# A change to a kernel

A Trainium2 kernel in raw Bass. Each change is traced through the code before it is run; then its result is given, and at the end why.

## The inputs

From the reference program:

~~~python
kernel_name = 'mk_recurrent_d1_jaxref_r4_e6d03b'
_drawn_inputs = setup_inputs
def setup_inputs(seed: int=0):
    np.random.seed(seed)
    _w = jnp.asarray
    def _L0_attn_setup():
        import jax, jax.numpy as jnp
        import numpy as np
        B, S, D = (8, 512, 256)
        key = jax.random.key(seed)
        k1, k2, k3, k4 = jax.random.split(key, 4)
        x = jax.random.normal(k1, (B, S, D), dtype=jnp.float32)
        W0 = jax.random.normal(k2, (D, D), dtype=jnp.float32) / jnp.sqrt(jnp.float32(D))
        Wkv = jax.random.normal(k3, (2 * D, D), dtype=jnp.float32) / jnp.sqrt(jnp.float32(D))
        bkv = jax.random.normal(k4, (2 * D,), dtype=jnp.float32) * 0.01
        eta = jnp.float32(0.1)
        return {'x': x, 'W0': W0, 'Wkv': Wkv, 'bkv': bkv, 'eta': eta}
    _L0_attn_in = _L0_attn_setup()
    def _L0_ffn_setup():
        import jax, jax.numpy as jnp
        import numpy as np
        HIDDEN = 256
        NUM_EXPERTS = 16
        TOP_K = 6
        EPS = 1e-10
        key = jax.random.key(seed)
        k1, k2, k3, k4 = jax.random.split(key, 4)
        tokens = jax.random.normal(k1, (4, 512, HIDDEN), dtype=jnp.float32)
        bound = 1.0 / np.sqrt(HIDDEN)
        router_w = jax.random.uniform(k2, (NUM_EXPERTS, HIDDEN), jnp.float32, -bound, bound)
        router_b = jax.random.uniform(k3, (NUM_EXPERTS,), jnp.float32, -bound, bound)
        expert_w = jax.random.normal(k4, (NUM_EXPERTS, HIDDEN, HIDDEN), dtype=jnp.float32) / np.sqrt(HIDDEN)
        return {'tokens': tokens, 'router_w': router_w, 'router_b': router_b, 'expert_w': expert_w}
    _L0_ffn_in = _L0_ffn_setup()
    _d = {'L0_attn_x': _L0_attn_in['x'], 'L0_attn_W0': _L0_attn_in['W0'], 'L0_attn_Wkv': _L0_attn_in['Wkv'], 'L0_attn_bkv': _L0_attn_in['bkv'], 'L0_attn_eta': _L0_attn_in['eta'], 'L0_ffn_router_w': _L0_ffn_in['router_w'], 'L0_ffn_router_b': _L0_ffn_in['router_b'], 'L0_ffn_expert_w': _L0_ffn_in['expert_w']}
    _x0 = _d['L0_attn_x']
    _d['L0_attn_x'] = jax.random.normal(jax.random.fold_in(jax.random.key(seed), 1), (8, 1024, 256), dtype=_x0.dtype)
    del _x0
    return _d
def setup_inputs(seed=0):
    import zlib
    import numpy as np
    out = dict(_drawn_inputs(seed))
    spreads = {}
    factors = {'L0_attn_bkv': 200.0}
    for name, (base, spread) in spreads.items():
        noise = np.random.default_rng([zlib.crc32(name.encode()), seed]).standard_normal(out[name].shape)
        drawn = base * np.exp(spread * noise) if base else spread * noise
        out[name] = jnp.asarray(drawn.astype(out[name].dtype))
    for name, factor in factors.items():
        out[name] = (out[name] * factor).astype(out[name].dtype)
    return out
~~~

## The kernel

This version passes the check below. Parts that the changes do not touch are left out, as marked.

~~~python
import concourse.bass as bass
from concourse import mybir
from contextlib import ExitStack
FP32 = mybir.dt.float32
FP16 = mybir.dt.float16
INT32 = mybir.dt.int32
ALU = mybir.AluOpType
ACT = mybir.ActivationFunctionType
AX = mybir.AxisListType
ABSMAX = bass.bass_isa.ReduceOp.max
P = 128
BATCH, STEPS, D = 8, 1024, 256
CHUNK_STEPS = P // BATCH
CHUNKS = STEPS // CHUNK_STEPS
HALVES = D // P
EXPERTS, TOP_K = 16, 6
GROUPS = EXPERTS // 2
EXPERT_BANKS = 4
LN_EPS, EPS = 1e-5, 1e-10
VR = D + EXPERTS
X_SCALE = 256.0
W_TOP = 1024.0
W_LOTS = 4
LOT = EXPERTS // W_LOTS
FIRST, LAST = 2, 4
ACT_GROUPS = (1, 5)
DVE_GROUPS = tuple(g for g in range(GROUPS) if g not in ACT_GROUPS)
ZS = 2 * len(DVE_GROUPS)
PS = 2 * len(ACT_GROUPS)
MAGIC = 0x5F3759DF
def program(nc, x_in, w0t_in, wvr_in, expert_in, b_in, rb_in, eta_in, out):
    ctx = ExitStack()
    with ctx:
        def sb(name, shape, dt=FP32):
            return ctx.enter_context(nc.sbuf_tensor(name, shape, dt))
        def pb(name, shape):
            return ctx.enter_context(nc.psum_tensor(name, shape, FP32))
        def sem(name):
            return ctx.enter_context(nc.semaphore(name))
        x_all = sb("x_all", [P, CHUNKS, D])
        w_raw = sb("w_raw", [P, HALVES, EXPERTS, D])
        w_hi = sb("w_hi", [P, HALVES, EXPERTS, D], FP16)
        w_lo = sb("w_lo", [P, HALVES, EXPERTS, D], FP16)
        vr_raw = sb("vr_raw", [P, HALVES, VR])
        vr_hi = sb("vr_hi", [P, HALVES, VR], FP16)
        vr_lo = sb("vr_lo", [P, HALVES, VR], FP16)
        state = sb("state", [P, HALVES, D])
# ... lines 48 to 50 left out
        neg_c = sb("neg_c", [P, 1])
        ident = sb("ident", [P, P])
        ones = sb("ones", [P, 1])
        lower = sb("lower", [P, P])
        upper = sb("upper", [P, P])
        absmax = sb("absmax", [P, 2 + W_LOTS])
        allmax = sb("allmax", [P, 2 + W_LOTS])
        power = sb("power", [P, 2 + W_LOTS])
        rpower = sb("rpower", [P, 2 + W_LOTS])
        scale = sb("scale", [P, 2 + W_LOTS])
        unscale = sb("unscale", [P, 2 + W_LOTS])
        un_e = sb("un_e", [P, EXPERTS])
# ... lines 63 to 75 left out
        xn = sb("xn", [P, 2, D])
# ... lines 77 to 86 left out
        s2 = sb("s2", [P, P])
        s1 = sb("s1", [P, P])
        s0 = sb("s0", [P, P])
        txt = sb("txt", [P, HALVES, P])
        neg_t1 = sb("neg_t1", [P, 1])
        err = sb("err", [P, 2, D])
        v = sb("v", [P, 2, D])
# ... lines 94 to 125 left out
        mem_bank = pb("mem_bank", [P, 512])
# ... lines 127 to 129 left out
        vr_loaded = sem("vr_loaded")
        w_loaded = [sem(f"w_loaded{n}") for n in range(W_LOTS)]
        stored = sem("stored")
        const_ready = sem("const_ready")
        mask_scaled = sem("mask_scaled")
        max_ready = sem("max_ready")
        allmax_ready = sem("allmax_ready")
        scale_ready = sem("scale_ready")
        hi_ready = sem("hi_ready")
        lo_ready = sem("lo_ready")
        setup_step = sem("setup_step")
        setup_pool = sem("setup_pool")
        state_ready = sem("state_ready")
        stat_step = sem("stat_step")
        newton = sem("newton")
        xn_ready = sem("xn_ready")
        transposed = sem("transposed")
# ... lines 147 to 168 left out
        tx_ready = sem("tx_ready")
        err_done = sem("err_done")
        err_ready = sem("err_ready")
        grad_done = sem("grad_done")
# ... lines 173 to 183 left out
        ROUTE, STAT, NEWTON = 15, 5, 13
        def past(k, n):
            return not isinstance(k, int) or k >= n
# ... lines 187 to 194 left out
        def exists(k):
            return not isinstance(k, int) or k < CHUNKS
# ... lines 197 to 208 left out
        def _(pool):
# ... lines 210 to 232 left out
            def newton_steps(k, r):
                pool.wait_ge(stat_step, STAT * (k + 1))
                base = NEWTON * k
                nc.gpsimd.tensor_tensor(nvh[:, r, :], vare[:, r, :], neg_half[:], ALU.mult).then_inc(newton, 1)
                for n in range(3):
                    guess, a, b, c = rs[n][:, r, :], nt_a[:, r, n:n + 1], nt_b[:, r, n:n + 1], nt_c[:, r, n:n + 1]
                    nc.gpsimd.tensor_tensor(a, guess, guess, ALU.mult).then_inc(newton, 1)
                    pool.wait_ge(newton, base + (4 * n + 2))
                    nc.gpsimd.tensor_tensor(b, a, nvh[:, r, :], ALU.mult).then_inc(newton, 1)
                    pool.wait_ge(newton, base + (4 * n + 3))
                    nc.gpsimd.tensor_tensor(c, b, three_halves[:], ALU.add).then_inc(newton, 1)
                    pool.wait_ge(newton, base + (4 * n + 4))
                    if n == 2 and past(k, 2):
                        pool.wait_ge(xn_ready, k - 1)
                    nc.gpsimd.tensor_tensor(rs[n + 1][:, r, :], guess, c, ALU.mult).then_inc(newton, 1)
                    if n < 2:
                        pool.wait_ge(newton, base + (4 * n + 5))
            pool.wait_ge(const_ready, 7)
            newton_steps(0, 0)
            newton_steps(1, 1)
            for n in range(2 + W_LOTS):
                pool.wait_ge(max_ready, n + 1)
                nc.gpsimd.partition_all_reduce(allmax[:, n:n + 1], absmax[:, n:n + 1], P,
                                               ABSMAX).then_inc(allmax_ready, 1)
            newton_steps(2, 0)
            def z_total(k, r):
                pool.wait_ge(z_step, ZS * (k + 1))
                nc.gpsimd.tensor_tensor(zeo[:], zacc[:, r, 0, :], zacc[:, r, 1, :], ALU.add).then_inc(z_sum, 1)
                pool.wait_ge(part_sum, 3 * (k + 1))
                pool.wait_ge(z_sum, 2 * k + 1)
                if past(k, 2):
                    pool.wait_ge(th_ready, k - 1)
                nc.gpsimd.tensor_tensor(z[:, r, :], zeo[:], parts[:], ALU.add).then_inc(z_sum, 1)
            def silu_of(k, r):
                pool.wait_ge(th_ready, k + 1)
                nc.gpsimd.tensor_tensor(zt[:], z[:, r, :], th[:, r, :], ALU.mult).then_inc(zt_ready, 1)
                pool.wait_ge(zt_ready, k + 1)
                if past(k, 2):
                    pool.wait_ge(sg_ready, k - 1)
                nc.gpsimd.tensor_tensor(silu2[:, r, :], z[:, r, :], zt[:], ALU.add).then_inc(silu_ready, 1)
            def result(k, r):
                pool.wait_ge(sg_ready, k + 1)
                nc.gpsimd.tensor_tensor(x_all[:, k, :], sg[:, r, :], x_all[:, k, :],
                                        ALU.add).then_inc(out_ready, 1)
            def body(k, r):
                if past(k, 1):
                    z_total(k - 1, 1 - r)
                pool.wait_ge(err_ready, k + 1)
                pool.wait_ge(v_ready, k + 1)
                if past(k, 2):
                    pool.wait_ge(sg_ready, k - 1)
                nc.gpsimd.tensor_tensor(y[:, r, :], err[:, r, :], v[:, r, :], ALU.add).then_inc(y_ready, 1)
                if past(k, 1):
                    silu_of(k - 1, 1 - r)
                pool.wait_ge(part_step, PS * k + 2)
                if past(k, 1):
                    pool.wait_ge(part_sum, 3 * k)
                nc.gpsimd.tensor_tensor(psum01[:], part[:, r, 0, :], part[:, r, 1, :],
                                        ALU.add).then_inc(part_sum, 1)
                if past(k, 1):
                    result(k - 1, 1 - r)
                if exists(k + 3):
                    newton_steps(k + 3, 1 - r)
                pool.wait_ge(part_step, PS * k + 4)
                nc.gpsimd.tensor_tensor(psum23[:], part[:, r, 2, :], part[:, r, 3, :],
                                        ALU.add).then_inc(part_sum, 1)
                pool.wait_ge(part_sum, 3 * k + 2)
                if past(k, 1):
                    pool.wait_ge(z_sum, 2 * k)
                nc.gpsimd.tensor_tensor(parts[:], psum01[:], psum23[:], ALU.add).then_inc(part_sum, 1)
# ... lines 303 to 308 left out
        def _(act):
# ... lines 310 to 317 left out
            def transposed_parts(k, r):
                act.wait_ge(transposed, k + 1)
                if past(k, 2):
                    act.wait_ge(group_done[EXPERT_BANKS - 1], 2 * (k - 1))
                nc.scalar.activation(xt_hi[:, r, :, :], t_bank[:, :, 0:P], ACT.Copy,
                                     scale=X_SCALE).then_inc(xh_ready, 1)
                if past(k, 1):
                    act.wait_ge(gram_done, k)
                nc.scalar.activation(xt[:], t_bank[:, :, 0:P], ACT.Copy).then_inc(xt_ready, 1)
            def tx_out(k, r):
                act.wait_ge(tx_done, k + 1)
                if past(k, 1):
                    act.wait_ge(err_ready, k)
                nc.scalar.activation(txt[:], mem_bank[:, 0:D].rearrange("p (h t) -> p h t", h=HALVES), ACT.Copy)
                nc.scalar.activation(neg_t1[:], mem_bank[:, D:D + 1], ACT.Copy, scale=-1.0).then_inc(tx_ready, 1)
            def group(k, r, n):
                g = ACT_GROUPS[n]
                bank = g % EXPERT_BANKS
                act.wait_ge(group_done[bank], 2 * k + (g // EXPERT_BANKS + 1))
                if n == 0:
                    act.wait_ge(route, ROUTE * (k + 1))
                    if past(k, 2):
                        act.wait_ge(part_sum, 3 * (k - 1))
                for j in range(2):
                    e = 2 * g + j
                    nc.scalar.activation(part[:, r, 2 * n + j, :], e_bank[bank][:, j * D:(j + 1) * D], ACT.Copy,
                                         scale=gate[:, r, e:e + 1]).then_inc(part_step, 1)
            def squares(k):
                act.wait_ge(p2_done, k + 1)
                nc.scalar.activation(n2[:, 0:P - 16], inv_bank[:, 0, 0:P - 16], ACT.Copy)
                nc.scalar.activation(n2t[:, 16:P], inv_bank[:, 1, 16:P], ACT.Copy).then_inc(n2_ready, 1)
            def fourths(k):
                act.wait_ge(p4_done, k + 1)
                nc.scalar.activation(n4[:, 0:P - 32], inv_bank[:, 0, 0:P - 32], ACT.Copy)
                nc.scalar.activation(n4t[:, 64:P], inv_bank[:, 1, 64:P], ACT.Copy).then_inc(n4_ready, 1)
            def exponent(k, r):
                act.wait_ge(route, ROUTE * k + 3)
                nc.scalar.activation(ex[:, r, 0:EXPERTS], logit[:, r, :], ACT.Exp, bias=neg_max[:, r, :],
                                     accum_out=ex_sum[:, r, :]).then_inc(ex_ready, 1)
            def tanh_of(k, r):
                act.wait_ge(z_sum, 2 * (k + 1))
                if past(k, 2):
                    act.wait_ge(silu_ready, k - 1)
                nc.scalar.activation(th[:, r, :], z[:, r, :], ACT.Tanh, scale=0.5).then_inc(th_ready, 1)
            act.wait_ge(vr_loaded, 16)
            act.wait_ge(scale_ready, 2)
            nc.scalar.activation(vr_hi[:, :, 0:D], vr_raw[:, :, 0:D], ACT.Copy, scale=scale[:, 0:1]).then_inc(hi_ready, 1)
            nc.scalar.activation(vr_hi[:, :, D:VR], vr_raw[:, :, D:VR], ACT.Copy,
                                 scale=scale[:, 1:2]).then_inc(hi_ready, 1)
            act.wait_ge(const_ready, 15)
            transposed_parts(0, 0)
            squares(0)
            exponent(0, 0)
            fourths(0)
            for n in range(W_LOTS):
                act.wait_ge(scale_ready, 3 + n)
                act.wait_ge(w_loaded[n], 16)
                lot = slice(n * LOT, (n + 1) * LOT)
                for h in range(HALVES):
                    last = nc.scalar.activation(w_hi[:, h, lot, :], w_raw[:, h, lot, :], ACT.Copy,
                                                scale=scale[:, 2 + n:3 + n])
                last.then_inc(hi_ready, 1)
            def body(k, r):
                if exists(k + 1):
                    transposed_parts(k + 1, 1 - r)
                tx_out(k, r)
                if past(k, 1):
                    tanh_of(k - 1, 1 - r)
                group(k, r, 0)
                if exists(k + 1):
                    squares(k + 1)
                    exponent(k + 1, 1 - r)
                    fourths(k + 1)
                group(k, r, 1)
            in_loop(act, body)
            last = CHUNKS - 1
            tanh_of(last, last % 2)
        @block.vector
        def _(dve):
            def stats_waits(k):
                dve.wait_ge(x_loaded, 16 * (k + 1))
            def stats_first(k, r):
                nc.vector.bn_stats(stats[:, r, :], x_all[:, k, :]).then_inc(stat_step, 1)
            def stats_second_waits(k):
                if past(k, 2):
                    dve.wait_ge(xn_ready, k - 1)
                dve.wait_ge(stat_step, STAT * k + 1)
            def stats_second(k, r):
                nc.vector.bn_aggr(mv[:, r, :], stats[:, r, :]).then_inc(stat_step, 1)
# ... lines 407 to 416 left out
            def stats_of(k, r):
                stats_waits(k)
                stats_first(k, r)
                stats_second_waits(k)
                stats_second(k, r)
                guess_of(k, r)
            def normalize(k, r):
                dve.wait_ge(newton, NEWTON * (k + 1))
                if past(k, 2):
                    dve.wait_ge(grad_done, k - 1)
                nc.vector.tensor_scalar(xn[:, r, :], x_all[:, k, :], mv[:, r, 0:1], rs[3][:, r, :],
                                        ALU.subtract, ALU.mult).then_inc(xn_ready, 1)
            def largest(n, src):
                nc.vector.tensor_reduce(absmax[:, n:n + 1], src, AX.XY if len(src.shape) == 3 else AX.XYZ, ALU.max,
                                        apply_absolute_value=True).then_inc(max_ready, 1)
            steps = [0]
            def link(ins):
                steps[0] += 1
                ins.then_inc(setup_step, 1)
                dve.wait_ge(setup_step, steps[0])
            def scale_of(n):
                dve.wait_ge(allmax_ready, n + 1)
                c = slice(n, n + 1)
                link(nc.vector.tensor_scalar(power[:, c], allmax[:, c], 2.0 ** -20, None, ALU.max))
                link(nc.vector.tensor_scalar(power[:, c].bitcast(INT32), power[:, c].bitcast(INT32), 0x7F800000, None,
                                             ALU.bitwise_and))
                link(nc.vector.reciprocal(rpower[:, c], power[:, c]))
                nc.vector.tensor_scalar(unscale[:, c], power[:, c], 1.0 / (W_TOP * X_SCALE), None, ALU.mult)
                link(nc.vector.tensor_scalar(scale[:, c], rpower[:, c], W_TOP, None, ALU.mult))
                nc.vector.tensor_copy(scale[:, c], scale[:, c]).then_inc(scale_ready, 1)
            def low_parts(k, r):
                dve.wait_ge(xh_ready, k + 1)
                if past(k, 1):
                    dve.wait_ge(group_done[EXPERT_BANKS - 1], 2 * (k - 1)) if past(k, 2) else None
                dve.wait_ge(xt_ready, k + 1)
                nc.vector.scalar_tensor_tensor(out=xt_lo[:, r, :, :], in0=t_bank[:, :, 0:P], scalar=X_SCALE,
                                               in1=xt_hi[:, r, :, :], op0=ALU.mult,
                                               op1=ALU.subtract).then_inc(xl_ready, 1)
            def gram_out(k):
                dve.wait_ge(gram_done, k + 1)
# ... lines 457 to 466 left out
            def top_logit_waits(k):
                dve.wait_ge(route, ROUTE * k + 1)
            def top_logit(k, r):
                base = ROUTE * k
                nc.vector.max(top_l[:, r, :], logit[:, r, :]).then_inc(route, 1)
                dve.wait_ge(route, base + 2)
                nc.vector.tensor_scalar(neg_max[:, r, :], top_l[:, r, 0:1], -1.0, None, ALU.mult).then_inc(route, 1)
# ... lines 474 to 485 left out
            def gates_norm(k, r):
                base = ROUTE * k
                dve.wait_ge(route, base + 8)
                nc.vector.tensor_tensor(denom[:, r, :], ex_eps[:, r, :], sel_sum[:, r, :], ALU.add).then_inc(route, 1)
                dve.wait_ge(route, base + 9)
                nc.vector.reciprocal(rdenom[:, r, :], denom[:, r, :]).then_inc(route, 1)
                dve.wait_ge(route, base + 10)
                nc.vector.tensor_scalar(acc[:, r, :], sel_sum[:, r, :], rdenom[:, r, :], EPS, ALU.mult,
                                        ALU.max).then_inc(route, 1)
                nc.vector.tensor_scalar(eps_term[:, r, :], sel_sum[:, r, :], rdenom[:, r, :], EPS, ALU.mult,
                                        ALU.mult).then_inc(route, 1)
            def gates_scaled(k, r):
# ... lines 498 to 505 left out
                nc.vector.scalar_tensor_tensor(out=gate[:, r, :], in0=sel[:, r, :], scalar=factor[:, r, :],
                                               in1=un_e[:], op0=ALU.mult, op1=ALU.mult).then_inc(route, 1)
            def identity_plus_eighth(k):
                dve.wait_ge(p8_done, k + 1)
                nc.vector.tensor_tensor(s3[:, 64:P], inv_bank[:, 0, 64:P], ident[:, 64:P], ALU.add).then_inc(s3_ready, 1)
            def add_product(k, done, dst, src, first, op, ready):
                dve.wait_ge(done, k + 1)
                nc.vector.tensor_tensor(dst[:, first:P], src[:, first:P], inv_bank[:, 0, first:P], op).then_inc(ready, 1)
            def err_out(k, r):
                dve.wait_ge(err_done, k + 1)
                dve.wait_ge(tx_ready, k + 1)
                if past(k, 2):
                    dve.wait_ge(y_ready, k - 1)
                nc.vector.scalar_tensor_tensor(out=err[:, r, :], in0=b_row[:], scalar=neg_t1[:], in1=mem_bank[:, 0:D],
                                               op0=ALU.mult, op1=ALU.add).then_inc(err_ready, 1)
            def update(k):
                dve.wait_ge(grad_done, k + 1)
                flat = state[:].rearrange("p h e -> p (h e)")
                nc.vector.scalar_tensor_tensor(out=flat, in0=mem_bank[:], scalar=neg_c[:], in1=flat,
                                               op0=ALU.mult, op1=ALU.add).then_inc(state_ready, 1)
            def group(k, r, n):
                g = DVE_GROUPS[n]
                bank = g % EXPERT_BANKS
                base = ZS * k
                dve.wait_ge(group_done[bank], 2 * k + (g // EXPERT_BANKS + 1))
                if n == 0:
                    dve.wait_ge(route, ROUTE * (k + 1))
                    if past(k, 2):
                        dve.wait_ge(z_sum, 2 * (k - 1))
                for j in range(2):
                    e = 2 * g + j
                    src = e_bank[bank][:, j * D:(j + 1) * D]
                    if n == 0:
                        nc.vector.tensor_scalar(zacc[:, r, j, :], src, gate[:, r, e:e + 1],
                                                None if j else eps_term[:, r, :], ALU.mult,
                                                ALU.bypass if j else ALU.add).then_inc(z_step, 1)
                    else:
                        dve.wait_ge(z_step, base + (2 * n + j - 1))
                        nc.vector.scalar_tensor_tensor(out=zacc[:, r, j, :], in0=src, scalar=gate[:, r, e:e + 1],
                                                       in1=zacc[:, r, j, :], op0=ALU.mult,
                                                       op1=ALU.add).then_inc(z_step, 1)
            def gated(k, r):
                dve.wait_ge(silu_ready, k + 1)
                dve.wait_ge(y_ready, k + 1)
                if past(k, 2):
                    dve.wait_ge(out_ready, k - 1)
                nc.vector.scalar_tensor_tensor(out=sg[:, r, :], in0=silu2[:, r, :], scalar=half_unq[:],
                                               in1=y[:, r, :], op0=ALU.mult, op1=ALU.mult).then_inc(sg_ready, 1)
            for k in range(2):
                stats_of(k, k)
            for k in range(2):
                normalize(k, k)
            dve.wait_ge(vr_loaded, 16)
            largest(0, vr_raw[:, :, 0:D])
            largest(1, vr_raw[:, :, D:VR])
            dve.wait_ge(small_loaded, 64)
            link(nc.vector.tensor_scalar(neg_c[:], eta[:], -2.0 / (BATCH * D), None, ALU.mult))
            dve.wait_ge(const_ready, 3)
            c_pos = power[:, 2:3]
            link(nc.vector.tensor_scalar(c_pos, neg_c[:], -1.0, None, ALU.mult))
            nc.vector.tensor_scalar(lower[:], lower[:], c_pos, None, ALU.mult).then_inc(mask_scaled, 1)
            nc.vector.tensor_scalar(upper[:], upper[:], c_pos, None, ALU.mult).then_inc(mask_scaled, 1)
            link(nc.vector.tensor_tensor(state[:], state[:], vr_raw[:, :, 0:D], ALU.subtract))
            scale_of(0)
            scale_of(1)
            for n, c in ((0, slice(0, D)), (1, slice(D, VR))):
                dve.wait_ge(hi_ready, n + 1)
                nc.vector.scalar_tensor_tensor(out=vr_lo[:, :, c], in0=vr_raw[:, :, c], scalar=scale[:, n:n + 1],
                                               in1=vr_hi[:, :, c], op0=ALU.mult, op1=ALU.subtract).then_inc(lo_ready, 1)
            link(nc.vector.tensor_scalar(q[:], scale[:, 0:1], X_SCALE, None, ALU.mult))
            nc.vector.tensor_scalar(half_unq[:], unscale[:, 0:1], 0.5, None, ALU.mult)
            nc.vector.tensor_scalar(b_row[:], b_row[:], q[:], None, ALU.mult).then_inc(setup_step, 1)
            steps[0] += 1
            nc.vector.tensor_scalar(state[:], state[:], q[:], None, ALU.mult).then_inc(state_ready, 1)
            dve.wait_ge(setup_step, steps[0])
            dve.wait_ge(mask_scaled, 2)
            dve.wait_ge(const_ready, 15)
            low_parts(0, 0)
            logits_out(0, 0)
            top_logit_waits(0)
            gram_out(0)
            top_logit(0, 0)
            dve.wait_ge(w_loaded[0], 16)
            largest(2, w_raw[:, :, 0:LOT, :])
            identity_plus_eighth(0)
            add_product(0, s2_done, s2, s3, 32, ALU.add, s2_ready)
            add_product(0, s1_done, s1, s2, 16, ALU.add, s1_ready)
            add_product(0, s0_done, s0, s1, 8, ALU.subtract, s0_ready)
            stats_of(2, 0)
            for n in range(W_LOTS):
                lot = slice(n * LOT, (n + 1) * LOT)
                scale_of(2 + n)
                if n + 1 < W_LOTS:
                    dve.wait_ge(w_loaded[n + 1], 16)
                    largest(3 + n, w_raw[:, :, (n + 1) * LOT:(n + 2) * LOT, :])
                for e in range(n * LOT, (n + 1) * LOT):
                    nc.vector.tensor_copy(un_e[:, e:e + 1], unscale[:, 2 + n:3 + n])
                dve.wait_ge(hi_ready, 3 + n)
                for h in range(HALVES):
                    dst = nc.vector.scalar_tensor_tensor(
                        out=w_lo[:, h, lot, :].rearrange("p e d -> p (e d)"),
                        in0=w_raw[:, h, lot, :].rearrange("p e d -> p (e d)"), scalar=scale[:, 2 + n:3 + n],
                        in1=w_hi[:, h, lot, :].rearrange("p e d -> p (e d)"), op0=ALU.mult, op1=ALU.subtract)
                dst.then_inc(lo_ready, 1)
            dve.wait_ge(ex_ready, 1)
            top_gates(0, 0)
            gates_norm(0, 0)
            gates_scaled(0, 0)
            def body(k, r):
                nxt, nn, nnn = exists(k + 1), exists(k + 2), exists(k + 3)
                if nxt:
                    low_parts(k + 1, 1 - r)
                group(k, r, 0)
                if nnn:
                    stats_waits(k + 3)
                err_out(k, r)
# ... lines 622 to 630 left out
                    top_logit(k + 1, 1 - r)
                if nnn:
                    stats_second(k + 3, 1 - r)
                if past(k, 1):
                    gated(k - 1, 1 - r)
                if nnn:
                    guess_of(k + 3, 1 - r)
                update(k)
                if nxt:
                    dve.wait_ge(ex_ready, k + 2)
                if nn:
# ... lines 642 to 644 left out
                group(k, r, 1)
                if nxt:
                    gates_norm(k + 1, 1 - r)
                group(k, r, 2)
                if nxt:
                    identity_plus_eighth(k + 1)
                group(k, r, 3)
# ... lines 652 to 663 left out
        def _(pe):
# ... lines 665 to 690 left out
            def squares(k):
                pe.wait_ge(n1_ready, k + 1)
                nc.tensor.matmul(inv_bank[:, 0, 0:P - 16], n1t[:], n1[:, 0:P - 16], start=True, stop=True)
                nc.tensor.matmul(inv_bank[:, 1, 16:P], n1[:], n1t[:, 16:P], start=True, stop=True).then_inc(p2_done, 1)
            def fourths(k):
                pe.wait_ge(n2_ready, k + 1)
                nc.tensor.matmul(inv_bank[:, 0, 0:P - 32], n2t[:], n2[:, 0:P - 32], start=True, stop=True)
                nc.tensor.matmul(inv_bank[:, 1, 64:P], n2[:], n2t[:, 64:P], start=True, stop=True).then_inc(p4_done, 1)
            def eighth(k):
                pe.wait_ge(n4_ready, k + 1)
                nc.tensor.matmul(inv_bank[:, 0, 64:P], n4[:], n4t[:, 64:P], start=True, stop=True).then_inc(p8_done, 1)
            def product(k, ready, left, right, first, done):
                pe.wait_ge(ready, k + 1)
                nc.tensor.matmul(inv_bank[:, 0, first:P], left[:], right[:, first:P], start=True,
                                 stop=True).then_inc(done, 1)
            def tx(k, r):
                pe.wait_ge(s0_ready, k + 1)
                pe.wait_ge(state_ready, k + 1)
                for h in range(HALVES):
                    nc.tensor.matmul(mem_bank[:, h * P:(h + 1) * P], xn[:, r, h * P:(h + 1) * P], s0[:],
                                     start=True, stop=True)
                nc.tensor.matmul(mem_bank[:, D:D + 1], s0[:], ones[:], start=True, stop=True).then_inc(tx_done, 1)
            def errors(k):
                pe.wait_ge(tx_ready, k + 1)
                for h in range(HALVES):
                    last = nc.tensor.matmul(mem_bank[:, 0:D], txt[:, h, :], state[:, h, :], start=(h == 0),
                                            stop=(h == HALVES - 1))
                last.then_inc(err_done, 1)
            def gradient(k, r):
                pe.wait_ge(err_ready, k + 1)
                for h in range(HALVES):
                    last = nc.tensor.matmul(mem_bank[:, h * D:(h + 1) * D], xn[:, r, h * P:(h + 1) * P],
                                            err[:, r, :], start=True, stop=True)
                last.then_inc(grad_done, 1)
            def experts(k, r, g):
                bank = g % EXPERT_BANKS
                if isinstance(k, int) and k == 0 and g < EXPERT_BANKS:
                    pass
                elif (g - EXPERT_BANKS) % GROUPS in ACT_GROUPS:
                    n = ACT_GROUPS.index((g - EXPERT_BANKS) % GROUPS)
                    pe.wait_ge(part_step, PS * (k if g >= EXPERT_BANKS else k - 1) + 2 * (n + 1))
                else:
                    n = DVE_GROUPS.index((g - EXPERT_BANKS) % GROUPS)
                    pe.wait_ge(z_step, ZS * (k if g >= EXPERT_BANKS else k - 1) + 2 * (n + 1))
                if isinstance(k, int) and k == 0:
                    pe.wait_ge(hi_ready, 3 + 2 * g // LOT)
                    pe.wait_ge(lo_ready, 3 + 2 * g // LOT)
                split_product(e_bank[bank][:], r, lambda h: w_hi[:, h, 2 * g:2 * g + 2, :],
                              lambda h: w_lo[:, h, 2 * g:2 * g + 2, :]).then_inc(group_done[bank], 1)
# ... lines 740 to 751 left out
            def body(k, r):
# ... lines 753 to 759 left out
                    values_and_logits(k + 1, 1 - r)
                    gram(k + 1)
                experts(k, r, 1)
                gradient(k, r)
                if more:
                    squares(k + 1)
                experts(k, r, 2)
# ... lines 767 to 782 left out
def kernel(L0_attn_x, L0_attn_W0, L0_attn_Wkv, L0_attn_bkv, L0_attn_eta, L0_ffn_router_w, L0_ffn_router_b,
# ... lines 784 to 787 left out
    def halves(w):
        return np.ascontiguousarray(np.asarray(w).reshape(HALVES, P, -1).transpose(1, 0, 2))
    x = np.asarray(L0_attn_x)
    wkv, bkv = np.asarray(L0_attn_Wkv), np.asarray(L0_attn_bkv)
    rows = x.transpose(1, 0, 2).reshape(CHUNKS, P, D).transpose(1, 0, 2)
# ... lines 793 to 803 left out
    args = [nc.dram_tensor(n, a.shape, mybir.dt.from_np(a.dtype), kind="ExternalInput").ap()
            for n, a in arrays.items()]
    out = nc.dram_tensor("out_rows", (P, CHUNKS, D), FP32, kind="ExternalOutput").ap()
# ... lines 807 to 811 left out
~~~

## The check

Each version is built for the chip and then run in the instruction-level simulator with its race detector on. The run must end, and the outputs must be finite and agree with the reference within bounds. A version can fail by a data race, a semaphore race, a deadlock, NaN or inf, wrong values, a read of memory that it has not written, or a refusal by the build. The simulator fills memory that was never written with NaN and refuses most reads of bytes that still belong to an earlier tile. The race detector takes semaphore waits and drains, with what follows from them, as order. Queue order serves between TensorE's matmuls and transposes, except in the row-tile case below; on another engine it does not order a compute instruction's write after an earlier compute instruction's read, whatever the distance. It also counts as data races, when nothing orders them, two engines on one PSUM bank and 32-partition quadrant, reads included; two matmuls from different row tiles of one tiling mode into one bank and quadrant; and two Pool instructions in which different Q7 cores both read or both write the same 16 partitions, the cores being counted from each operand's start partition. A wait on an engine's compute instruction covers its earlier compute instructions. Most reads of SBUF or PSUM bytes last written under another tensor's name are refused, padding included.

## Change 1, to the kernel above

~~~diff
--- before.py
+++ after.py
@@ -3,11 +3,12 @@
 from contextlib import ExitStack
 FP32 = mybir.dt.float32
 FP16 = mybir.dt.float16
+FP32R = mybir.dt.float32r
 INT32 = mybir.dt.int32
 ALU = mybir.AluOpType
 ACT = mybir.ActivationFunctionType
 AX = mybir.AxisListType
-ABSMAX = bass.bass_isa.ReduceOp.max
+ALL_ADD = bass.bass_isa.ReduceOp.add
 P = 128
 BATCH, STEPS, D = 8, 1024, 256
 CHUNK_STEPS = P // BATCH
@@ -19,7 +20,7 @@
 LN_EPS, EPS = 1e-5, 1e-10
 VR = D + EXPERTS
 X_SCALE = 256.0
-W_TOP = 1024.0
+W_TOP = 16384.0
 W_LOTS = 4
 LOT = EXPERTS // W_LOTS
 FIRST, LAST = 2, 4
@@ -28,6 +29,7 @@
 ZS = 2 * len(DVE_GROUPS)
 PS = 2 * len(ACT_GROUPS)
 MAGIC = 0x5F3759DF
+EXPONENT = 0x7F800000
 def program(nc, x_in, w0t_in, wvr_in, expert_in, b_in, rb_in, eta_in, out):
     ctx = ExitStack()
     with ctx:
@@ -53,8 +55,12 @@
         ones = sb("ones", [P, 1])
         lower = sb("lower", [P, P])
         upper = sb("upper", [P, P])
-        absmax = sb("absmax", [P, 2 + W_LOTS])
-        allmax = sb("allmax", [P, 2 + W_LOTS])
+        squares_p = sb("squares_p", [P, 2 + W_LOTS])
+        squares_all = sb("squares_all", [P, 2 + W_LOTS])
+        clamped = sb("clamped", [P, 2 + W_LOTS])
+        halved = sb("halved", [P, 2 + W_LOTS], INT32)
+        shifted = sb("shifted", [P, 2 + W_LOTS], INT32)
+        c_pos = sb("c_pos", [P, 1])
         power = sb("power", [P, 2 + W_LOTS])
         rpower = sb("rpower", [P, 2 + W_LOTS])
         scale = sb("scale", [P, 2 + W_LOTS])
@@ -87,7 +93,14 @@
         s2 = sb("s2", [P, P])
         s1 = sb("s1", [P, P])
         s0 = sb("s0", [P, P])
-        txt = sb("txt", [P, HALVES, P])
+        tx_hi = sb("tx_hi", [P, HALVES, P], FP32R)
+        tx_lo = sb("tx_lo", [P, HALVES, P], FP32R)
+        xn_hi = sb("xn_hi", [P, D], FP32R)
+        xn_lo = sb("xn_lo", [P, D], FP32R)
+        err_hi = sb("err_hi", [P, D], FP32R)
+        err_lo = sb("err_lo", [P, D], FP32R)
+        state_hi = sb("state_hi", [P, HALVES, D], FP32R)
+        state_lo = sb("state_lo", [P, HALVES, D], FP32R)
         neg_t1 = sb("neg_t1", [P, 1])
         err = sb("err", [P, 2, D])
         v = sb("v", [P, 2, D])
@@ -132,14 +145,21 @@
         stored = sem("stored")
         const_ready = sem("const_ready")
         mask_scaled = sem("mask_scaled")
-        max_ready = sem("max_ready")
-        allmax_ready = sem("allmax_ready")
+        squares_ready = sem("squares_ready")
+        all_ready = sem("all_ready")
         scale_ready = sem("scale_ready")
         hi_ready = sem("hi_ready")
         lo_ready = sem("lo_ready")
         setup_step = sem("setup_step")
         setup_pool = sem("setup_pool")
         state_ready = sem("state_ready")
+        state_high = sem("state_high")
+        state_low = sem("state_low")
+        rows_high = sem("rows_high")
+        rows_low = sem("rows_low")
+        err_high = sem("err_high")
+        err_low = sem("err_low")
+        tx_low = sem("tx_low")
         stat_step = sem("stat_step")
         newton = sem("newton")
         xn_ready = sem("xn_ready")
@@ -251,10 +271,11 @@
             newton_steps(0, 0)
             newton_steps(1, 1)
             for n in range(2 + W_LOTS):
-                pool.wait_ge(max_ready, n + 1)
-                nc.gpsimd.partition_all_reduce(allmax[:, n:n + 1], absmax[:, n:n + 1], P,
-                                               ABSMAX).then_inc(allmax_ready, 1)
-            newton_steps(2, 0)
+                pool.wait_ge(squares_ready, n + 1)
+                nc.gpsimd.partition_all_reduce(squares_all[:, n:n + 1], squares_p[:, n:n + 1], P,
+                                               ALL_ADD).then_inc(all_ready, 1)
+                if n == 2:
+                    newton_steps(2, 0)
             def z_total(k, r):
                 pool.wait_ge(z_step, ZS * (k + 1))
                 nc.gpsimd.tensor_tensor(zeo[:], zacc[:, r, 0, :], zacc[:, r, 1, :], ALU.add).then_inc(z_sum, 1)
@@ -270,11 +291,16 @@
                 if past(k, 2):
                     pool.wait_ge(sg_ready, k - 1)
                 nc.gpsimd.tensor_tensor(silu2[:, r, :], z[:, r, :], zt[:], ALU.add).then_inc(silu_ready, 1)
+            def low_rows(k, r):
+                pool.wait_ge(rows_high, k + 1)
+                nc.gpsimd.tensor_tensor(xn_lo[:], xn[:, r, :], xn_hi[:].bitcast(FP32),
+                                        ALU.subtract).then_inc(rows_low, 1)
             def result(k, r):
                 pool.wait_ge(sg_ready, k + 1)
                 nc.gpsimd.tensor_tensor(x_all[:, k, :], sg[:, r, :], x_all[:, k, :],
                                         ALU.add).then_inc(out_ready, 1)
             def body(k, r):
+                low_rows(k, r)
                 if past(k, 1):
                     z_total(k - 1, 1 - r)
                 pool.wait_ge(err_ready, k + 1)
@@ -328,8 +354,20 @@
                 act.wait_ge(tx_done, k + 1)
                 if past(k, 1):
                     act.wait_ge(err_ready, k)
-                nc.scalar.activation(txt[:], mem_bank[:, 0:D].rearrange("p (h t) -> p h t", h=HALVES), ACT.Copy)
+                nc.scalar.activation(tx_hi[:], mem_bank[:, 0:D].rearrange("p (h t) -> p h t", h=HALVES), ACT.Copy)
                 nc.scalar.activation(neg_t1[:], mem_bank[:, D:D + 1], ACT.Copy, scale=-1.0).then_inc(tx_ready, 1)
+            def high_rows(k, r):
+                if past(k, 1):
+                    act.wait_ge(grad_done, k)
+                    act.wait_ge(rows_low, k)
+                act.wait_ge(xn_ready, k + 1)
+                nc.scalar.activation(xn_hi[:], xn[:, r, :], ACT.Copy).then_inc(rows_high, 1)
+            def high_err(k, r):
+                act.wait_ge(err_ready, k + 1)
+                nc.scalar.activation(err_hi[:], err[:, r, :], ACT.Copy).then_inc(err_high, 1)
+            def high_state(k):
+                act.wait_ge(state_ready, k + 1)
+                nc.scalar.activation(state_hi[:], state[:], ACT.Copy).then_inc(state_high, 1)
             def group(k, r, n):
                 g = ACT_GROUPS[n]
                 bank = g % EXPERT_BANKS
@@ -359,35 +397,55 @@
                 if past(k, 2):
                     act.wait_ge(silu_ready, k - 1)
                 nc.scalar.activation(th[:, r, :], z[:, r, :], ACT.Tanh, scale=0.5).then_inc(th_ready, 1)
+            def lot_squares(n):
+                act.wait_ge(w_loaded[n], 16)
+                lot = slice(n * LOT, (n + 1) * LOT)
+                nc.scalar.activation(w_lo[:, :, lot, :].rearrange("p h e d -> p h (e d)"),
+                                     w_raw[:, :, lot, :].rearrange("p h e d -> p h (e d)"), ACT.Square,
+                                     accum_out=squares_p[:, 2 + n:3 + n]).then_inc(squares_ready, 1)
+            def lot_high(n):
+                act.wait_ge(scale_ready, 3 + n)
+                lot = slice(n * LOT, (n + 1) * LOT)
+                nc.scalar.activation(w_hi[:, :, lot, :].rearrange("p h e d -> p h (e d)"),
+                                     w_raw[:, :, lot, :].rearrange("p h e d -> p h (e d)"), ACT.Copy,
+                                     scale=scale[:, 2 + n:3 + n]).then_inc(hi_ready, 1)
             act.wait_ge(vr_loaded, 16)
+            nc.scalar.activation(vr_lo[:, :, 0:D], vr_raw[:, :, 0:D], ACT.Square,
+                                 accum_out=squares_p[:, 0:1]).then_inc(squares_ready, 1)
+            nc.scalar.activation(vr_lo[:, :, D:VR], vr_raw[:, :, D:VR], ACT.Square,
+                                 accum_out=squares_p[:, 1:2]).then_inc(squares_ready, 1)
+            lot_squares(0)
             act.wait_ge(scale_ready, 2)
             nc.scalar.activation(vr_hi[:, :, 0:D], vr_raw[:, :, 0:D], ACT.Copy, scale=scale[:, 0:1]).then_inc(hi_ready, 1)
             nc.scalar.activation(vr_hi[:, :, D:VR], vr_raw[:, :, D:VR], ACT.Copy,
                                  scale=scale[:, 1:2]).then_inc(hi_ready, 1)
             act.wait_ge(const_ready, 15)
             transposed_parts(0, 0)
+            lot_squares(1)
             squares(0)
             exponent(0, 0)
             fourths(0)
-            for n in range(W_LOTS):
-                act.wait_ge(scale_ready, 3 + n)
-                act.wait_ge(w_loaded[n], 16)
-                lot = slice(n * LOT, (n + 1) * LOT)
-                for h in range(HALVES):
-                    last = nc.scalar.activation(w_hi[:, h, lot, :], w_raw[:, h, lot, :], ACT.Copy,
-                                                scale=scale[:, 2 + n:3 + n])
-                last.then_inc(hi_ready, 1)
+            lot_high(0)
+            lot_squares(2)
+            lot_squares(3)
+            lot_high(1)
             def body(k, r):
                 if exists(k + 1):
                     transposed_parts(k + 1, 1 - r)
                 tx_out(k, r)
+                high_rows(k, r)
                 if past(k, 1):
                     tanh_of(k - 1, 1 - r)
+                else:
+                    lot_high(2)
+                    lot_high(3)
+                high_err(k, r)
                 group(k, r, 0)
                 if exists(k + 1):
                     squares(k + 1)
                     exponent(k + 1, 1 - r)
                     fourths(k + 1)
+                high_state(k)
                 group(k, r, 1)
             in_loop(act, body)
             last = CHUNKS - 1
@@ -426,24 +484,31 @@
                     dve.wait_ge(grad_done, k - 1)
                 nc.vector.tensor_scalar(xn[:, r, :], x_all[:, k, :], mv[:, r, 0:1], rs[3][:, r, :],
                                         ALU.subtract, ALU.mult).then_inc(xn_ready, 1)
-            def largest(n, src):
-                nc.vector.tensor_reduce(absmax[:, n:n + 1], src, AX.XY if len(src.shape) == 3 else AX.XYZ, ALU.max,
-                                        apply_absolute_value=True).then_inc(max_ready, 1)
             steps = [0]
             def link(ins):
                 steps[0] += 1
                 ins.then_inc(setup_step, 1)
                 dve.wait_ge(setup_step, steps[0])
             def scale_of(n):
-                dve.wait_ge(allmax_ready, n + 1)
+                dve.wait_ge(all_ready, n + 1)
                 c = slice(n, n + 1)
-                link(nc.vector.tensor_scalar(power[:, c], allmax[:, c], 2.0 ** -20, None, ALU.max))
-                link(nc.vector.tensor_scalar(power[:, c].bitcast(INT32), power[:, c].bitcast(INT32), 0x7F800000, None,
+                link(nc.vector.tensor_scalar(clamped[:, c], squares_all[:, c], 2.0 ** -40, None, ALU.max))
+                link(nc.vector.tensor_scalar(halved[:, c], clamped[:, c].bitcast(INT32), 1, None,
+                                             ALU.logical_shift_right))
+                link(nc.vector.tensor_scalar(shifted[:, c], halved[:, c], float(129 << 22), None, ALU.add))
+                link(nc.vector.tensor_scalar(power[:, c].bitcast(INT32), shifted[:, c], EXPONENT, None,
                                              ALU.bitwise_and))
                 link(nc.vector.reciprocal(rpower[:, c], power[:, c]))
-                nc.vector.tensor_scalar(unscale[:, c], power[:, c], 1.0 / (W_TOP * X_SCALE), None, ALU.mult)
-                link(nc.vector.tensor_scalar(scale[:, c], rpower[:, c], W_TOP, None, ALU.mult))
-                nc.vector.tensor_copy(scale[:, c], scale[:, c]).then_inc(scale_ready, 1)
+                link(nc.vector.tensor_scalar(unscale[:, c], power[:, c], 1.0 / (W_TOP * X_SCALE), None, ALU.mult))
+                nc.vector.tensor_scalar(scale[:, c], rpower[:, c], W_TOP, None, ALU.mult).then_inc(scale_ready, 1)
+            def lot_low(n):
+                lot = slice(n * LOT, (n + 1) * LOT)
+                dve.wait_ge(hi_ready, 3 + n)
+                nc.vector.scalar_tensor_tensor(
+                    out=w_lo[:, :, lot, :].rearrange("p h e d -> p h (e d)"),
+                    in0=w_raw[:, :, lot, :].rearrange("p h e d -> p h (e d)"), scalar=scale[:, 2 + n:3 + n],
+                    in1=w_hi[:, :, lot, :].rearrange("p h e d -> p h (e d)"), op0=ALU.mult,
+                    op1=ALU.subtract).then_inc(lo_ready, 1)
             def low_parts(k, r):
                 dve.wait_ge(xh_ready, k + 1)
                 if past(k, 1):
@@ -511,6 +576,18 @@
             def add_product(k, done, dst, src, first, op, ready):
                 dve.wait_ge(done, k + 1)
                 nc.vector.tensor_tensor(dst[:, first:P], src[:, first:P], inv_bank[:, 0, first:P], op).then_inc(ready, 1)
+            def low_tx(k):
+                dve.wait_ge(tx_ready, k + 1)
+                nc.vector.tensor_tensor(tx_lo[:], mem_bank[:, 0:D].rearrange("p (h t) -> p h t", h=HALVES),
+                                        tx_hi[:].bitcast(FP32), ALU.subtract).then_inc(tx_low, 1)
+            def low_err(k, r):
+                dve.wait_ge(err_high, k + 1)
+                nc.vector.tensor_tensor(err_lo[:], err[:, r, :], err_hi[:].bitcast(FP32),
+                                        ALU.subtract).then_inc(err_low, 1)
+            def low_state(k):
+                dve.wait_ge(state_high, k + 1)
+                nc.vector.tensor_tensor(state_lo[:], state[:], state_hi[:].bitcast(FP32),
+                                        ALU.subtract).then_inc(state_low, 1)
             def err_out(k, r):
                 dve.wait_ge(err_done, k + 1)
                 dve.wait_ge(tx_ready, k + 1)
@@ -555,16 +632,14 @@
                 stats_of(k, k)
             for k in range(2):
                 normalize(k, k)
-            dve.wait_ge(vr_loaded, 16)
-            largest(0, vr_raw[:, :, 0:D])
-            largest(1, vr_raw[:, :, D:VR])
+            stats_of(2, 0)
             dve.wait_ge(small_loaded, 64)
             link(nc.vector.tensor_scalar(neg_c[:], eta[:], -2.0 / (BATCH * D), None, ALU.mult))
             dve.wait_ge(const_ready, 3)
-            c_pos = power[:, 2:3]
-            link(nc.vector.tensor_scalar(c_pos, neg_c[:], -1.0, None, ALU.mult))
-            nc.vector.tensor_scalar(lower[:], lower[:], c_pos, None, ALU.mult).then_inc(mask_scaled, 1)
-            nc.vector.tensor_scalar(upper[:], upper[:], c_pos, None, ALU.mult).then_inc(mask_scaled, 1)
+            link(nc.vector.tensor_scalar(c_pos[:], neg_c[:], -1.0, None, ALU.mult))
+            nc.vector.tensor_scalar(lower[:], lower[:], c_pos[:], None, ALU.mult).then_inc(mask_scaled, 1)
+            nc.vector.tensor_scalar(upper[:], upper[:], c_pos[:], None, ALU.mult).then_inc(mask_scaled, 1)
+            dve.wait_ge(vr_loaded, 16)
             link(nc.vector.tensor_tensor(state[:], state[:], vr_raw[:, :, 0:D], ALU.subtract))
             scale_of(0)
             scale_of(1)
@@ -576,8 +651,9 @@
             nc.vector.tensor_scalar(half_unq[:], unscale[:, 0:1], 0.5, None, ALU.mult)
             nc.vector.tensor_scalar(b_row[:], b_row[:], q[:], None, ALU.mult).then_inc(setup_step, 1)
             steps[0] += 1
-            nc.vector.tensor_scalar(state[:], state[:], q[:], None, ALU.mult).then_inc(state_ready, 1)
-            dve.wait_ge(setup_step, steps[0])
+            link(nc.vector.tensor_scalar(state[:], state[:], q[:], None, ALU.mult))
+            nc.vector.tensor_copy(state_hi[:], state[:]).then_inc(state_high, 1)
+            low_state(0)
             dve.wait_ge(mask_scaled, 2)
             dve.wait_ge(const_ready, 15)
             low_parts(0, 0)
@@ -585,36 +661,27 @@
             top_logit_waits(0)
             gram_out(0)
             top_logit(0, 0)
-            dve.wait_ge(w_loaded[0], 16)
-            largest(2, w_raw[:, :, 0:LOT, :])
+            scale_of(2)
             identity_plus_eighth(0)
+            scale_of(3)
             add_product(0, s2_done, s2, s3, 32, ALU.add, s2_ready)
+            lot_low(0)
             add_product(0, s1_done, s1, s2, 16, ALU.add, s1_ready)
             add_product(0, s0_done, s0, s1, 8, ALU.subtract, s0_ready)
-            stats_of(2, 0)
-            for n in range(W_LOTS):
-                lot = slice(n * LOT, (n + 1) * LOT)
-                scale_of(2 + n)
-                if n + 1 < W_LOTS:
-                    dve.wait_ge(w_loaded[n + 1], 16)
-                    largest(3 + n, w_raw[:, :, (n + 1) * LOT:(n + 2) * LOT, :])
-                for e in range(n * LOT, (n + 1) * LOT):
-                    nc.vector.tensor_copy(un_e[:, e:e + 1], unscale[:, 2 + n:3 + n])
-                dve.wait_ge(hi_ready, 3 + n)
-                for h in range(HALVES):
-                    dst = nc.vector.scalar_tensor_tensor(
-                        out=w_lo[:, h, lot, :].rearrange("p e d -> p (e d)"),
-                        in0=w_raw[:, h, lot, :].rearrange("p e d -> p (e d)"), scalar=scale[:, 2 + n:3 + n],
-                        in1=w_hi[:, h, lot, :].rearrange("p e d -> p (e d)"), op0=ALU.mult, op1=ALU.subtract)
-                dst.then_inc(lo_ready, 1)
             dve.wait_ge(ex_ready, 1)
             top_gates(0, 0)
             gates_norm(0, 0)
+            scale_of(4)
+            scale_of(5)
+            lot_low(1)
+            link(nc.vector.tensor_copy(un_e[:].rearrange("p (n e) -> p n e", e=LOT),
+                                       unscale[:, 2:2 + W_LOTS].unsqueeze(2).broadcast_to([P, W_LOTS, LOT])))
             gates_scaled(0, 0)
             def body(k, r):
                 nxt, nn, nnn = exists(k + 1), exists(k + 2), exists(k + 3)
                 if nxt:
                     low_parts(k + 1, 1 - r)
+                low_tx(k)
                 group(k, r, 0)
                 if nnn:
                     stats_waits(k + 3)
@@ -631,11 +698,15 @@
                     top_logit(k + 1, 1 - r)
                 if nnn:
                     stats_second(k + 3, 1 - r)
-                if past(k, 1):
-                    gated(k - 1, 1 - r)
+                low_err(k, r)
                 if nnn:
                     guess_of(k + 3, 1 - r)
+                if not past(k, 1):
+                    lot_low(2)
+                    lot_low(3)
                 update(k)
+                if past(k, 1):
+                    gated(k - 1, 1 - r)
                 if nxt:
                     dve.wait_ge(ex_ready, k + 2)
                 if nn:
@@ -645,6 +716,7 @@
                 group(k, r, 1)
                 if nxt:
                     gates_norm(k + 1, 1 - r)
+                low_state(k + 1)
                 group(k, r, 2)
                 if nxt:
                     identity_plus_eighth(k + 1)
@@ -705,22 +777,34 @@
                                  stop=True).then_inc(done, 1)
             def tx(k, r):
                 pe.wait_ge(s0_ready, k + 1)
-                pe.wait_ge(state_ready, k + 1)
+                if past(k, 1):
+                    pe.wait_ge(state_ready, k)
                 for h in range(HALVES):
                     nc.tensor.matmul(mem_bank[:, h * P:(h + 1) * P], xn[:, r, h * P:(h + 1) * P], s0[:],
                                      start=True, stop=True)
                 nc.tensor.matmul(mem_bank[:, D:D + 1], s0[:], ones[:], start=True, stop=True).then_inc(tx_done, 1)
             def errors(k):
                 pe.wait_ge(tx_ready, k + 1)
+                pe.wait_ge(tx_low, k + 1)
+                pe.wait_ge(state_high, k + 1)
+                pe.wait_ge(state_low, k + 1)
+                dst = mem_bank[:, 0:D]
                 for h in range(HALVES):
-                    last = nc.tensor.matmul(mem_bank[:, 0:D], txt[:, h, :], state[:, h, :], start=(h == 0),
+                    nc.tensor.matmul(dst, tx_hi[:, h, :], state_hi[:, h, :], start=(h == 0), stop=False)
+                    nc.tensor.matmul(dst, tx_hi[:, h, :], state_lo[:, h, :], start=False, stop=False)
+                    last = nc.tensor.matmul(dst, tx_lo[:, h, :], state_hi[:, h, :], start=False,
                                             stop=(h == HALVES - 1))
                 last.then_inc(err_done, 1)
-            def gradient(k, r):
-                pe.wait_ge(err_ready, k + 1)
+            def gradient(k):
+                pe.wait_ge(rows_high, k + 1)
+                pe.wait_ge(rows_low, k + 1)
+                pe.wait_ge(err_high, k + 1)
+                pe.wait_ge(err_low, k + 1)
                 for h in range(HALVES):
-                    last = nc.tensor.matmul(mem_bank[:, h * D:(h + 1) * D], xn[:, r, h * P:(h + 1) * P],
-                                            err[:, r, :], start=True, stop=True)
+                    dst, rows = mem_bank[:, h * D:(h + 1) * D], slice(h * P, (h + 1) * P)
+                    nc.tensor.matmul(dst, xn_hi[:, rows], err_hi[:], start=True, stop=False)
+                    nc.tensor.matmul(dst, xn_hi[:, rows], err_lo[:], start=False, stop=False)
+                    last = nc.tensor.matmul(dst, xn_lo[:, rows], err_hi[:], start=False, stop=True)
                 last.then_inc(grad_done, 1)
             def experts(k, r, g):
                 bank = g % EXPERT_BANKS
@@ -760,7 +844,7 @@
                     values_and_logits(k + 1, 1 - r)
                     gram(k + 1)
                 experts(k, r, 1)
-                gradient(k, r)
+                gradient(k)
                 if more:
                     squares(k + 1)
                 experts(k, r, 2)
~~~

### Trace

1. Hunks in order.
- Constants: `FP32R`, `ALL_ADD`, `EXPONENT`, and `W_TOP` 1024 to 16384.
- Tensors: `absmax`/`allmax` become `squares_p`, `squares_all`, `clamped`, `halved`, `shifted`, `c_pos`. `txt` becomes `tx_hi`/`tx_lo`, and hi/lo pairs arrive for xn, err and state.
- Semaphores: `squares_ready`, `all_ready`, `state_high`/`low`, `rows_high`/`low`, `err_high`/`low`, `tx_low`.
- Pool: sum reduce, `newton_steps(2, 0)` after n == 2, `low_rows`.
- ACT: `tx_hi`, `high_rows`, `high_err`, `high_state`, `lot_squares`, `lot_high`. Lots 2 and 3 move into body 0.
- DVE: `scale_of` takes a root by bits; `lot_low`, `low_tx`, `low_err`, `low_state`; the setup is reordered, and `gated` follows `update`.
- PE: `tx` waits `state_ready` k, and `errors` and `gradient` use three products in `mem_bank`.

2. Does the bit root give a power above every magnitude? For S = 1.0 the bits are 127<<23. `halved` is 127<<22, adding 129<<22 gives 256<<22 = 128<<23, and the mask leaves 2.0. For S in [4^m, 4^(m+1)) the result is 2^(m+1), above sqrt(S), hence above max|w|. The add runs in fp32 and rounds bits of about 2^30 to some 64 units, which matters only next to a boundary and then doubles the power. Sums stay below 2^31. Scaled values stay under 16384, inside fp16. A lot has 4·65536 values of variance 1/256, so S is about 1024, the scale about 256 and elements about 16. Hi plus lo keep roughly 22 bits. `unscale` uses the same `W_TOP`, and `q` and `half_unq` follow. Values agree.

3. Are the columns ordered inside `scale_of`? Every step up to `unscale` passes through `link`. The last write, `scale`, only raises `scale_ready`. DVE readers of `scale` come after `hi_ready` n+1 or 3+n, which ACT raises after its own `scale_ready` wait. `un_e` reads `unscale` after linked writes and is itself linked before `gates_scaled`. No gap remains.

4. Who writes `squares_p`, and does the scratch output race? ACT Square writes junk into `vr_lo` and `w_lo` and sums into an fp32 column, the same accumulator form as `exponent`. Later DVE writes of those bytes wait on `hi_ready`, raised by ACT after the Square. The w_raw load is covered by `act.wait_ge(w_loaded[n], 16)`, and DVE inherits it through `hi_ready`; the removed DVE waits on `w_loaded` are replaced that way.

5. Does setup deadlock? ACT raises `squares_ready` 3 before waiting `scale_ready` 2. Pool reduces 0, 1 and 2, then newton 2 wants `stat_step` 15, supplied by `stats_of(2, 0)`, now before DVE's first `scale_of`. Its second statistic needs `xn_ready` 1, already raised by `normalize(0)`. `lot_squares(1)` precedes ACT `squares(0)`, so `scale_of(3)` gets `all_ready` 4. `lot_high(0)` needs `scale_ready` 3, raised before `identity_plus_eighth(0)`. Then `lot_squares(2)` and `(3)` feed `scale_of(4)` and `(5)`, and `lot_high(1)` needs `scale_ready` 4 and feeds `lot_low(1)`. The order is acyclic.

6. Do lots 2 and 3 arrive in body 0? ACT does `lot_high(2)`, `lot_high(3)` with `scale_ready` 6 already reachable, then `high_err(0)`. DVE `low_err(0)` waits `err_high` 1, then does `lot_low(2)` and `(3)`, raising `lo_ready` to 6. PE needs `3 + 2 * g // LOT`: g = 2 gives 4, available from setup; g = 4 gives 5, after the gradient. DVE group g = 4 is later than `lot_low`. For k ≥ 1 or a register k, `past(k, 1)` is true, so these run once.

7. Are the state counts right after the setup increment was dropped? `update(k)` makes `state_ready` k+1. `tx(k)` waits k, so `tx(0)` waits for none, and it reads only `xn`, `s0`, `ones`, all behind `s0_ready`. `state_high` gets 1 from DVE in setup, then k+2 from `high_state(k)`. `low_state(k+1)` waits k+2, and `errors(k)` waits k+1 on both. At k = 63 ACT reaches 65 and `low_state(64)` waits 65. The two incrementing engines are ordered, since `high_state(0)` follows `update(0)`, which follows `low_state(0)`.

8. Write-after-read on state: queue order on DVE does not serve between `low_state(k)` and `update(k)`. The chain is `state_low` k+1 to `errors(k)`, then `gradient(k)`, then `grad_done` k+1, which `update` waits for. The ACT read is covered by `state_high` likewise. `high_state(k)` overwrites `state_hi` after `state_ready` k+1, behind `errors(k)`.

9. Rows and errors. `high_rows(k)` waits `grad_done` k and `rows_low` k before rewriting `xn_hi`. Pool rewrites `xn_lo` only after `rows_high` k+1, which carries that `grad_done`. `normalize(k+2)` waits `grad_done` k+1, and `gradient(k)` waited for both readers of `xn`. `high_err(k)` waits `err_ready` k+1, behind `errors(k)`, hence behind `gradient(k-1)` and `err_low` k. `err[:, r]` two chunks later is covered the same way, and by `y_ready` for Pool.

10. `mem_bank` conflicts? ACT reads after `tx_done`; DVE `low_tx` reads after `tx_ready`, whose increment covers both ACT reads. `errors` waits `tx_ready` and `tx_low`. `err_out` waits `err_done`, `gradient` waits `err_high` (behind `err_ready`), `update` waits `grad_done`, and `tx(k+1)` waits `state_ready` k+1. One engine at a time.

11. Accumulation bits: a start clears the whole bank, as the PSUM page of the Trainium skill says. `errors` has one start in six matmuls. In `gradient` the h = 1 start comes after all three h = 0 matmuls, so no open sum is lost.

12. Do the loops deadlock in a middle trip, k = 10? ACT `high_rows(10)` precedes `tanh_of(9)`; Pool `low_rows(10)` precedes `z_total(9)`, which needs `z_step` 120 from DVE's previous trip. Then `high_err(10)` and `low_err(10)` allow `gradient(10)`. `gated(9)` after `update(10)` needs `silu_ready` 10, which Pool raises without `sg_ready` 10. `result(9)` follows.
DVE `low_state(11)` waits for ACT `high_state(10)`, behind `fourths(11)`. PE's position for `fourths` is in the omitted part of `body`. A position after `experts(7)`, which needs DVE group g = 3, would close a cycle; the printed order puts `squares` before `experts(k, r, 2)`, so nothing shown closes one.

13. Operands: no GpSimd operand is in PSUM. `low_tx` has one PSUM input. All start at partition 0. `float32r` operands are written under that dtype and paired in matmuls; the bitcasts read the same tensor. The Trainium skill does not say how float32r rounds, but the low part subtracts what was stored. Growth is about 9 KiB on roughly 128 KiB of large buffers plus small ones; the full sum cannot be formed.

14. Forecast: no fault was found in the printed lines. The riskiest new access is `low_state(k)` reading `state` before `update(k)` writes it, closed by `pe.wait_ge(state_low, k + 1)` ahead of `grad_done`. Remaining risk is the unseen PE order and builder rules for float32r. The version is expected to pass.

Verdict before the run: it passes the check (chance of passing: 80 in 100).

### Result

The version passed the check.

## Why change 1 passed

A near version read memory that it had not written, or went out of bounds:

~~~text
RuntimeError: Attempt to read data for sbuf tensor un_e (id: 32) accessed memory that's partially uninitialized
~~~

From that version to this one:

~~~diff
--- before.py
+++ after.py
@@ -504,6 +504,4 @@
             def lot_low(n):
                 lot = slice(n * LOT, (n + 1) * LOT)
-                for e in range(n * LOT, (n + 1) * LOT):
-                    nc.vector.tensor_copy(un_e[:, e:e + 1], unscale[:, 2 + n:3 + n])
                 dve.wait_ge(hi_ready, 3 + n)
                 nc.vector.scalar_tensor_tensor(
@@ -674,8 +672,10 @@
             top_gates(0, 0)
             gates_norm(0, 0)
-            gates_scaled(0, 0)
             scale_of(4)
             scale_of(5)
             lot_low(1)
+            link(nc.vector.tensor_copy(un_e[:].rearrange("p (n e) -> p n e", e=LOT),
+                                       unscale[:, 2:2 + W_LOTS].unsqueeze(2).broadcast_to([P, W_LOTS, LOT])))
+            gates_scaled(0, 0)
             def body(k, r):
                 nxt, nn, nnn = exists(k + 1), exists(k + 2), exists(k + 3)
~~~

The fault most easily made here concerns `un_e`. `gates_scaled(0, 0)` reads it as `in1=un_e[:]`, all 16 columns, in DVE setup. This change moves the last two lots out of setup: `lot_low(2)` and `lot_low(3)` now run inside body 0. The columns must therefore be filled apart from the lots. The passing version runs `scale_of(4)` and `scale_of(5)` first, so all four lot columns of `unscale` exist. One linked `tensor_copy` then spreads `unscale[:, 2:2 + W_LOTS]` over 4 × 4 columns, and only after that does `gates_scaled(0, 0)` read.

In the near version the copies stood inside `lot_low(n)`, four columns per call, and `gates_scaled(0, 0)` stood before `scale_of(4)`. Only `lot_low(0)` had run by then, so 4 of 16 columns were written and 12 were not. The message names `un_e` and "partially uninitialized", which fits; it does not name the reading instruction, which is likely the gate product.

The deciding rule is the check's own: a version can fail by a read of memory that it has not written. The old kernel was protected by its setup loop, which filled `un_e` for all lots before the first gates.

The trace in hindsight. The forecast was right. Step 3 decided the case: "is itself linked before `gates_scaled`" names the copy whose placement the near version got wrong, though it treats order rather than coverage of all 16 columns. The closing step ranked the read of `state` before `update(k)` as riskiest; that chain does hold, through `state_low`. Recounts agree: `lo_ready` 4, 5 and 6 for lots 1 to 3, `state_high` 65 at the end, `z_step` 120 at k = 10, growth of 9216 bytes per partition, without the 76 bytes of new small columns. Step 12 left the PE place of `fourths` open in omitted lines, and step 13 left float32r legality and total space open. The run settles all three for the build and simulator; chip behaviour is not run.

To carry over. When per-lot setup work is moved into the first loop trip, list every small table that the moved helper also filled, and check that a read of the whole table in setup still finds every column written.
